# A change to a kernel

A Trainium2 kernel in raw Bass. Each change is traced through the code before it is run; then its result is given, and at the end why.

## The inputs

From the reference program:

~~~python
kernel_name = 'mk_adaln_d1_jaxref_r8_e8f9ed'
~~~

The reference program's inputs, by name, type and shape:

~~~text
L0_attn_x: float32 [8, 256, 128]
L0_attn_W_qkv: float32 [384, 128]
L0_attn_W_o: float32 [128, 128]
L0_ffn_W1: float32 [128, 512]
L0_ffn_b1: float32 [512]
L0_ffn_W2: float32 [512, 128]
L0_ffn_b2: float32 [128]
L0_ffn_ln_gamma: float32 [128]
L0_ffn_ln_beta: float32 [128]
L0_ffn_Wr: float32 [128, 8]
L0_ffn_br: float32 [8]
L0_c: float32 [8, 128]
L0_wmod: float32 [128, 768]
~~~

## The kernel

This version passes the check below. Parts that the changes do not touch are left out, as marked.

~~~python
from contextlib import ExitStack
import math
import numpy as np
import concourse.bass as bass
from concourse import mybir
F32 = mybir.dt.float32
BF16 = mybir.dt.bfloat16
U32 = mybir.dt.uint32
ALU = mybir.AluOpType
ACT = mybir.ActivationFunctionType
AX = mybir.AxisListType
P = 128
B, S, D = 8, 256, 128
NH, HD = 16, 8
NBLK = S // P
FF = 512
NC = FF // P
NE = 8
G = 4
# ... lines 20 to 26 left out
E_LAG = 5
AT_N1, AT_T, AT_QK, AT_SPLIT, AT_V = -10, -8, -7, -6, -5
AT_NMT = G
AT_OT, AT_Y = E_LAG + G + 1, E_LAG + G + 2
NBITS = 31
NEG = -1.0e30
EPS = 1e-5
ROTS = 4
K_STAT = int(P * FF * 0.1 / 2)
# ... lines 36 to 55 stand in the diff
B2_MASK_STEP = 23
F1_ORDER = (0, 2, 1, 3, 4, 5, 6, 7)
F1_LATE = F1_ORDER[2:]
F1_STEPS = {36: (0,), 37: (1,), 38: (2,), 39: (3,)}
# ... lines 60 to 66 stand in the diff
TOP, BOT = 0, 1
SIGNED_TOP = 2 * (P * FF - K_STAT) - P * FF
SIGNED_BOT = 2 * (K_STAT - 1) - HALF * ON_ACT
def adaln_block(nc, x, w_qkv, w_o, w1, b1, w2, b2, gamma, beta, wr, br, c, wmod,
                k_const, q_const, ident_c, parts_dram, rows_dram, thr_dram, out):
    with ExitStack() as ctx:
        def sb(name, shape, dt=F32):
            return ctx.enter_context(nc.sbuf_tensor(name, shape, dt))
        def sem(name):
            return ctx.enter_context(nc.semaphore(name))
        x_all = sb("x_all", [P, B, NBLK, D])
        ident = sb("ident", [P, P])
        mask5 = sb("mask5", [P, HG + 1, P], BF16)
        ones_b = sb("ones_b", [P, P], BF16)
# ... lines 81 to 94 left out
        vecs = sb("vecs", [NC + 3, P])
        cols = sb("cols", [P, NC + 3])
# ... lines 97 to 110 stand in the diff
        rs1 = sb("rs1", [P, B * NBLK])
        mhalf = sb("mhalf", [P, B * NBLK])
# ... lines 113 to 118 left out
        Vx = sb("Vx", [P, 4, NBLK, NH, 32])
# ... lines 120 to 130 left out
        cand = sb("cand", [P, 2], U32)
# ... lines 132 to 144 stand in the diff
        eul = sb("eul", [P, 4, NE])
# ... lines 146 to 149 left out
        hid = sb("hid", [P, 2, NC, 4 * P])
        yt = sb("yt", [P, 2, 4, D])
# ... lines 152 to 165 stand in the diff
        b2a = yt_flat[:, 0:D]
        banks = [ctx.enter_context(nc.psum_tensor(f"bank{i}", [P, 512], F32)) for i in range(8)]
        psS, psE, psO, psU, psQ, psX = banks[0:2], banks[2:4], banks[4], banks[5], banks[6], banks[7]
        bits_x = psX[:, B1_COLS - 8:B1_COLS - 6].bitcast(U32)
        x_in = [sem(f"x_in{b}") for b in range(B)]
        names = ["qkvw_in", "wo_in", "q0_done", "q0_hi", "q0_res", "q0_mid", "q0_split", "q0_written", "c_in", "ident_in", "wmod_in", "modrow_in", "wa_act", "wa_dve", "vec_in", "wa_in", "w1_in", "w2_in", "bc_in", "thr_out", "thr_in", "mask_set",
                 "pool_set", "half_set", "dve_set", "act_set", "pe_set",
                 "ln_stat", "var_done", "ln_rstd", "neg_mean", "n1_done", "t_done", "h1_done", "qk_done", "v_done", "v_out",
                 "hi_done", "res_done", "mid_done", "split_done", "s_done", "max_done", "nmT_done", "nm_split", "nmr_done", "nm_self",
# ... lines 175 to 188 stand in the diff
        mrow_in = [sem(f"mrow_in{i}") for i in range(2)]
        psF = (psS[0], psS[1], psQ, psE[0])
# ... lines 191 to 193 left out
        def batch_at(t, offset):
            k = t - offset
            return k // G if k % G == 0 and 0 <= k // G < B else None
# ... lines 197 to 203 left out
        SETS = {}
# ... lines 205 to 209 left out
        ACT_SETS = {name: k + 1 for k, name in enumerate(("c_e", "cols", "wrg", "beta", "cb", "cg"))}
        @block.sync
        def _(sp):
            def fixed_rows(r):
                sp.dma_start(Qs[R_PROD:R_S, r].rearrange("r h t -> r (h t)"), q_const).then_inc(const_in[r], 16)
                sp.dma_start(Ks[R_PROD:R_E, r].rearrange("r h t -> r (h t)"), k_const).then_inc(const_in[r], 16)
# ... lines 216 to 221 stand in the diff
            sp.dma_start(wa[0:HALF, :], w1.rearrange("(p r) f -> p (r f)", r=2)).then_inc(q["wa_in"], 16)
            sp.dma_start(wa[HALF:P, :], w2.rearrange("(p r) d -> p (r d)", r=8)).then_inc(q["wa_in"], 16)
            sp.dma_start(wmod_sb[:, 2 * D:6 * D], wmod[:, 2 * D:6 * D]).then_inc(q["modrow_in"], 16)
# ... lines 225 to 230 left out
            sp.dma_start(br_bc[:, :], br.partition_broadcast(P)).then_inc(q["vec_in"], 16)
            def bias_rows():
                sp.dma_start(b1_bc[:, :], b1.partition_broadcast(P)).then_inc(q["bc_in"], 16)
# ... lines 234 to 248 stand in the diff
                sp.wait_ge(q["split_done"], 1)
# ... lines 250 to 291 left out
# ... lines 292 to 313 stand in the diff
            for p in range(NPAIR - 1):
# ... lines 315 to 323 left out
        def _(gp):
            gp.memset(ones_b[:, :], 1.0).then_inc(q["pool_set"], 1)
            gp.memset(cand[:, :].bitcast(F32), 2.0 - 2.0 ** -23).then_inc(q["cand_done"], 1)
            gp.memset(mask5[:, 0:HG, :], 0.0).then_inc(q["pool_set"], 1)
# ... lines 328 to 333 stand in the diff
                gp.tensor_scalar(ve1[:, n0:n1_], mv1[:, n0:n1_, 1], EPS, None, op0=ALU.add).then_inc(q["pool_self"], 1)
                gp.tensor_scalar(nm1[:, n0:n1_], mv1[:, n0:n1_, 0], -1.0, None, op0=ALU.mult).then_inc(q["neg_mean"], 1)
# ... lines 336 to 348 left out
            def lower_parts(b):
# ... lines 350 to 355 left out
# ... lines 356 to 362 stand in the diff
                ks = slice(NBLK * batches[0], NBLK * (batches[-1] + 1))
                own[0] += 1
                gp.wait_ge(q[ready], batches[-1] + 1)
                gp.tensor_scalar(ve[:, ks], mv[:, ks, 1], EPS, None, op0=ALU.add).then_inc(q["pool_self"], 1)
                gp.wait_ge(q["pool_self"], own[0])
                gp.tensor_tensor(rs[:, ks], ve[:, ks], mhalf[:, ks], op=ALU.pow).then_inc(q[done], 1)
            def second_rstd(b):
# ... lines 370 to 405 stand in the diff
            for t in range(T_END):
# ... lines 407 to 422 left out
                b = batch_at(t, AT_SPLIT)
                if b is not None:
                    lower_parts(b)
                if 0 <= t - WO_STEP < B:
# ... lines 427 to 450 stand in the diff
# ... lines 451 to 458 left out
            def high_parts(b):
# ... lines 460 to 464 left out
                act.activation(part8[:, b % 2, 0:4:3, :], psQ.rearrange("p (a t) -> p a t", a=2),
                               ACT.Copy).then_inc(q["hi_done"], 1)
# ... lines 467 to 474 stand in the diff
                act.activation(Vx[:, b % 4, :, :, 0:HD],
                               psQ[:, 0:S].rearrange("p (i h d) -> p i h d", i=NBLK, h=NH),
# ... lines 477 to 500 left out
            def sign_count(n, col, width):
# ... lines 502 to 507 left out
                act.activation(scratch, wa[:, 0:width], ACT.Sign, bias=cand[:, col:col + 1].bitcast(F32),
                               scale=-(1.0 - 2.0 ** -24), accum_out=acc[:, col:col + 1]).then_inc(q["m_act"], 1)
            def c_act_h(p):
                act.wait_ge(q["h2T_psum"], p + 1)
# ... lines 512 to 518 stand in the diff
                    if n == 0 and ch == 0:
                        act.wait_ge(q["raw_act"], NC)
# ... lines 521 to 526 left out
                    if n == 1 and ch == 0:
                        act.wait_ge(q["b1p_done"], 1)
                    bias = b1p[:, ch:ch + 1] if w else cols[:, ch:ch + 1]
# ... lines 530 to 544 stand in the diff
# ... lines 545 to 553 left out
            for t in range(T_END):
# ... lines 555 to 576 left out
# ... lines 577 to 583 stand in the diff
                if n == 0:
                    act.wait_ge(q["f1_done"], ch + 1)
# ... lines 586 to 606 left out
        def _(pe):
            mm = nc.tensor.matmul
            tr = nc.tensor.transpose
            ones4 = ones_b[:, :].unsqueeze(1).broadcast_to([P, HG, P])
            def spare(k):
                for _ in range(k):
                    mm(psU.rearrange("p (a k) -> p a k", a=HG), ones_b[:, :], ones4, start=True, stop=True)
            pe.wait_ge(q["pool_set"], 1)
            spare(6)
# ... lines 616 to 622 stand in the diff
                last = mm(psE[0][:, j * B:(j + 1) * B], wmod_sb[:, j * D:(j + 1) * D], c_s[:, :], start=True, stop=True)
            last.then_inc(q["pe_set"], 1)
            def vectors():
                pe.wait_ge(q["vec_in"], 16 * 6)
                pe.wait_ge(q["dve_set"], SETS["wo"])
                tr(psO[:, 0:NC + 3], vecs[:, :], ident[0:NC + 3, 0:NC + 3]).then_inc(q["pe_set"], 1)
# ... lines 629 to 635 stand in the diff
                if b is None:
# ... lines 637 to 718 left out
            free_x = [None]
            def claim_x(reader):
                if free_x[0]:
# ... lines 722 to 750 stand in the diff
                    pe.wait_ge(q["max_done"], 3 * G * B)
                else:
                    pe.wait_ge(q["raw_dve"], 1)
                mm(bank[:, :], w1_sb[:, ch * P:(ch + 1) * P], h2T[:, n // 2], start=True, stop=True).then_inc(q["f1_done"], 1)
            def f1(n, chunks=range(NC)):
# ... lines 756 to 762 stand in the diff
                    if n != F1_LATE[0]:
                        pe.wait_ge(q["gelu_done"], 4 * F1_LATE[F1_LATE.index(n) - 1] + ch + 1)
                    elif ch < 3:
                        pe.wait_ge(q["raw_dve"], ch + 2)
                    else:
                        pe.wait_ge(q["exp_done"], 3 * G * B)
                    mm(psF[ch][:, :], wt[:, ch * P:(ch + 1) * P], h2T[:, p % 2], start=True, stop=True).then_inc(q["f1_done"], 1)
# ... lines 770 to 818 left out
            def values(b):
                pe.wait_ge(q["res_done"], b + 1)
                if b == 0:
                    pe.wait_ge(q["dve_set"], SETS["wv"])
                for i in range(NBLK):
# ... lines 824 to 841 stand in the diff
            spare(4)
# ... lines 843 to 845 left out
            for t in range(T_END):
# ... lines 847 to 851 left out
                if b is not None:
# ... lines 853 to 857 left out
                    for i in range(NBLK):
                        last = mm(psO[0:2 * NH, i * P:(i + 1) * P], nmHL[:, b % 2, i, :], mask5[:, HG, :], start=True, stop=True)
# ... lines 860 to 866 stand in the diff
                if t:
                    s_unit(t, 1)
# ... lines 869 to 874 stand in the diff
                s_unit(t, 2)
# ... lines 876 to 883 stand in the diff
                    claim_x((q["at_out"], b + 1))
                    pe.wait_ge(q["a_done"], G // 2 * (b + 1))
# ... lines 886 to 902 left out
                if b is not None:
# ... lines 904 to 920 stand in the diff
                        claim_x((q["b1p_done"], 1))
                if t in H_STEP:
# ... lines 923 to 932 stand in the diff
# ... lines 933 to 948 left out
        def _(v):
            ve = nc.vector
            own = [0]
            def then_self(inst):
                own[0] += 1
                inst.then_inc(q["dve_self"], 1)
                v.wait_ge(q["dve_self"], own[0])
            def absolute(dst, src):
                return ve.tensor_scalar(dst.bitcast(U32), src.bitcast(U32), 0x7FFFFFFF, None, op0=ALU.bitwise_and)
# ... lines 958 to 987 left out
            for i in range(NBLK):
# ... lines 989 to 998 stand in the diff
                              psS[0][:, P:2 * P].rearrange("p (h d) -> p h d", h=NH)))
            ds(ve.tensor_copy(wvT[:, :], psS[0][:, 2 * P:3 * P]))
            ln1(1)
            def first_split():
# ... lines 1003 to 1009 left out
                ve.tensor_tensor(part8[:, 0, 5], resid[:, 1], part8[:, 0, 4], op=ALU.subtract).then_inc(q["split_done"], 1)
# ... lines 1011 to 1025 stand in the diff
            def dve_counts(n):
# ... lines 1027 to 1061 left out
            def second_stats(b):
                v.wait_ge(q["x2_done"], b + 1)
                for i in range(NBLK):
                    last = ve.bn_stats(st1[:, NBLK * b + i, :], x_all[:, b, i, :])
                then_self(last)
# ... lines 1067 to 1102 stand in the diff
            def router_weights(p):
                v.wait_ge(q["ex_done"], p + 1)
                ve.tensor_reduce(esum[:, :], ex[:, :, :], axis=AX.X, op=ALU.add)
                then_self(ve.tensor_reduce(esum1[:, :], ex[:, :, 1:NE], axis=AX.X, op=ALU.add))
                then_self(ve.reciprocal(esum[:, :], esum[:, :]))
                ve.tensor_tensor(pr[:, p % 2, 0, :], ex[:, :, 0], esum[:, :], op=ALU.mult)
                then_self(ve.tensor_tensor(pr[:, p % 2, 1, :], esum1[:, :], esum[:, :], op=ALU.mult))
                if p:
                    v.wait_ge(q["ob_done"], p)
                for w in range(2):
                    last = ve.tensor_tensor(yt[:, w], (b2p_bc if w else b2_bc)[:, :].unsqueeze(1).broadcast_to([P, 4, D]),
                                            pr[:, p % 2, w, :].unsqueeze(2).broadcast_to([P, 4, D]), op=ALU.mult)
                then_self(last)
                then_self(ve.tensor_tensor(yt[:, 1], yt[:, 1], yt[:, 0], op=ALU.add))
            def combine(n):
# ... lines 1118 to 1124 left out
                for k, (bank, blocks) in enumerate(pieces):
# ... lines 1126 to 1132 left out
                    if w:
                        for i in blocks[::NBLK]:
# ... lines 1135 to 1140 stand in the diff
                        xp = x_all[:, 2 * p:2 * p + 2].rearrange("p b i d -> p (b i) d")
                        ve.tensor_tensor(ob[:, p % 2, bs], yt[:, 1, bs], xp[:, bs], op=ALU.add).then_inc(q["ob_done"], 1)
# ... lines 1143 to 1154 left out
            def tiers(low, high, w, dst, tmp, k, done):
                then_self(ve.tensor_scalar(tmp, high, float(k - 1), None, op0=ALU.is_le))
                then_self(ve.scalar_tensor_tensor(dst, low, float(k - 1), tmp, op0=ALU.is_le, op1=ALU.is_gt))
                then_self(ve.tensor_tensor(dst, dst, tmp, op=ALU.subtract))
                then_self(ve.scalar_tensor_tensor(dst, w, 0.8, dst, op0=ALU.mult, op1=ALU.mult))
                ve.tensor_tensor(dst, dst, w, op=ALU.add).then_inc(q[done], 1)
            def bias_sizes():
                v.wait_ge(q["bc_in"], 32)
                v.wait_ge(q["act_set"], ACT_SETS["cols"])
                absolute(colsa[:, :], cols[:, :])
# ... lines 1165 to 1171 stand in the diff
                    last = ve.tensor_scalar(b2m[:, k], b2a[:, :], colsa[:, NC:NC + 1], None, op0=op)
                last.then_inc(q["b2m_done"], 1)
# ... lines 1174 to 1197 left out
            for t in range(T_END):
# ... lines 1199 to 1214 left out
                b = batch_at(t, AT_SPLIT)
                if b is not None:
                    remainder(b)
                maxima(t, 2)
                if t == B1_USE:
                    perturb_b1()
                b = batch_at(t + 1, AT_NMT)
                if b is not None:
# ... lines 1223 to 1228 stand in the diff
                    pu = psU.rearrange("p (i h r) -> p i h r", i=NBLK, h=2 * HG)
# ... lines 1230 to 1232 left out
                        v.wait_ge(q["at_done"], b - 1)
# ... lines 1234 to 1254 stand in the diff
                    ln1(LN1_AT[t])
                if t == ROWS_STEP + 1:
                    router_constants()
                if t == SIZE_STEP:
                    bias_sizes()
                if t == B2_MASK_STEP:
                    b2_masks()
                flat = lambda a: a.rearrange("p c d -> p (c d)")
                if t == W1_STEP:
                    find_tiers("w1_in", w1_sb[:, :], w1p[:, :], thr[:, 0:1], thr[:, 1:2])
                if t == W1_STEP + 1:
# ... lines 1266 to 1268 left out
                if t == W2_STEP + 1:
# ... lines 1270 to 1283 stand in the diff
def bf16_bits(a):
# ... lines 1285 to 1287 left out
    sp = []
# ... lines 1289 to 1305 left out
def kernel(**inputs):
# ... lines 1307 to 1309 left out
    arrays = {f"in_{short}": np.ascontiguousarray(inputs[name]) for name, short in _INS}
# ... lines 1311 to 1317 stand in the diff
    adaln_block(nc, *args, parts, rows, thr, out)
    r = run_bass_kernel_spmd(nc, [arrays], core_ids=[0])
    return r.results[0]["out_0"]
~~~

## The check

Each version is built for the chip and then run in the instruction-level simulator with its race detector on. The run must end, and the outputs must be finite and agree with the reference within bounds. A version can fail by a data race, a semaphore race, a deadlock, NaN or inf, wrong values, a read of memory that it has not written, or a refusal by the build. The simulator fills memory that was never written with NaN and refuses most reads of bytes that still belong to an earlier tile.

## Change 1, to the kernel above

~~~diff
--- before.py
+++ after.py
@@ -36,20 +36,19 @@
 K_B1 = int(FF * 0.1 / 2)
 K_B2 = int(D * 0.1 / 2)
 SIGNS_STEP, VEC_STEP, ROWS_STEP, SIZE_STEP, BIAS_STEP, WO_STEP = 0, 0, 1, 7, 31, 7
-ROW_DMAS = 4
 T_END = AT_Y + G * (B - 1) + 1
 LN1_AT = {1: 3, 4: 4, 8: 5, 12: 6, 16: 7}
-AT_STAT2, AT_STAT3 = AT_Y + 1, AT_Y + 3
+AT_STAT2 = AT_Y
 LATE = 5
-RSTD2_AT = {AT_Y + G * b + 1: b for b in range(B - 1)}
+RSTD2_AT = {AT_Y + G * b + (b >= LATE): b for b in range(B - 1)}
 NORM2_AT = {AT_Y + G * b + 1 + (b >= LATE): b for b in range(B - 1)}
-H2_AT = {AT_Y + G * b + 2 + (b >= LATE): b for b in range(B - 1)}
-RSTD3_AT = {22: 0, 30: 1, 38: 2}
+MOMENT_STEP, SQUARE_STEP = 34, 32
 W1_STEP, W2_STEP = 33, 38
 SLOT = [t for t in range(-2, B * G) if t not in (23, 27, 31)]
-B1_AT, B1_USE = (8, 9, 12, 13, 16, 17, 18, 20), 27
-B1_RANKS = {21: (0,), 22: (1,), 23: (2, 3), 24: (4,), 25: (5,), 26: (6, 7)}
+B1_AT, B1_USE = (12, 16, 18, 20), 27
+B1_RANKS = {22: (0,), 24: (1,), 26: (2, 3)}
 B1_COLS = P * NC - 2 * NC
+MSQ_COLS = 4 * (NE + 1)
 FFN_STEP = E_LAG + B * G
 H_STEP = (25, 30)
 AHEAD = {26: (0, 0), 27: (0, 1), 28: (0, 2), 29: (0, 3), 31: (2, 0), 32: (2, 1), 33: (2, 2), 34: (2, 3)}
@@ -60,7 +59,7 @@
 NF = 4
 assert len(SLOT) == NBITS and SLOT[-1] < W1_STEP
 NPAIR = B // 2
-POOL_SETS = 9
+POOL_SETS = 10
 HALF_SETS = 12
 HALF = P // 2
 ON_ACT = FF
@@ -97,14 +96,15 @@
         colsa = sb("colsa", [P, NC + 3])
         b1p = sb("b1p", [P, NC])
         wr_sb = sb("wr_sb", [P, NE])
-        wrg = sb("wrg", [P, NE])
+        wrg = sb("wrg", [P, NE + 1])
         gsum = sb("gsum", [P, 2 * NE])
         c_in = sb("c_in", [B, D])
         c_t = sb("c_t", [P, B])
         c_e = sb("c_e", [P, B])
         c_s = sb("c_s", [P, B])
         modT = sb("modT", [P, 2, B])
-        rows_bc = sb("rows_bc", [P, B, 4, D])
+        mod2T = sb("mod2T", [P, 2, B])
+        rows_bc = sb("rows_bc", [P, B, 2, D])
         st1 = sb("st1", [P, B * NBLK, 6])
         mv1 = sb("mv1", [P, B * NBLK, 2])
         ve1 = sb("ve1", [P, B * NBLK])
@@ -132,13 +132,14 @@
         cur = sb("cur", [P, 2], U32)
         thr = sb("thr", [P, 4], U32)
         nm1 = sb("nm1", [P, B * NBLK])
-        n2 = sb("n2", [P, 4, D])
-        h2 = sb("h2", [P, NPAIR, 4, D])
+        n2 = sb("n2", [P, B * NBLK, D])
         h2T = sb("h2T", [P, 2, 4 * P])
-        mv3 = sb("mv3", [P, B * NBLK, 2])
-        ve3 = sb("ve3", [P, B * NBLK])
-        rs3 = sb("rs3", [P, B * NBLK])
-        lgT = sb("lgT", [NE, 4 * P])
+        sq = sb("sq", [P, 4 * P])
+        mean3 = sb("mean3", [P, 4])
+        msq3 = sb("msq3", [P, 4])
+        ve3 = sb("ve3", [P, 4 * NPAIR])
+        rs3 = sb("rs3", [P, 4 * NPAIR])
+        row_t = sb("row_t", [B, 2, D])
         lg = sb("lg", [P, 4, NE])
         lt = sb("lt", [P, 4, NE])
         ex = sb("ex", [P, 4, NE])
@@ -152,14 +153,15 @@
         ob = sb("ob", [P, 2, 4, D])
         b2t = sb("b2t", [P, D])
         b2m = sb("b2m", [P, 2, P], BF16)
-        rmask = hid.rearrange("p a c t -> p (a c t)").bitcast(BF16).rearrange("p (m k c t) -> p m k c t", m=2, k=2, c=NC)[:, 1]
+        rmask = hid.rearrange("p a c t -> p (a c t)").bitcast(BF16).rearrange("p (m k c t) -> p m k c t", m=2, k=2, c=NC)[:, 1, 0]
+        b1_over = sb("b1_over", [P, NC])
         rtmp = sb("rtmp", [P, NC])
         yt_flat = yt.rearrange("p a i d -> p (a i d)")
         ahead = [t[:, 0].rearrange("p h t -> p (h t)").bitcast(F32).rearrange("p (c t) -> p c t", c=NC) for t in (Qs, Ks)]
         wqkv_in = yt_flat[:, 0:3 * D].rearrange("p (j d) -> p j d", j=3)
         wo_in = yt_flat[:, 3 * D:4 * D]
         wmod_sb = ob.rearrange("p a i d -> p (a i d)")[:, 0:6 * D]
-        rows = lgT.rearrange("e (r d) -> e r d", r=4)
+        rows = row_t
         rowt = n2[0:B, 0:2, :]
         beta_w = n2[:, 2, :]
         b1a = b1_bc
@@ -175,14 +177,13 @@
                  "e_done", "exp_done", "sel_done", "pv_done", "u_done", "ut_done",
                  "rd_done", "a_done", "at_done", "at_out", "y_done", "x2_done", "rows_out",
                  "wog_done", "cand_done", "m_dve", "m_act",
-                 "tot_done", "cond_done", "ln2_stat", "ln2_rstd", "n2_done", "h2_done", "gate_in", "ln3_stat", "ln3_rstd",
+                 "tot_done", "cond_done", "ln2_stat", "ln2_rstd", "n2_done", "gate_in", "gb_in", "sq_done", "sq_sum", "ln3_var", "ln3_rstd",
                  "h2T_psum", "h2T_done", "lg_psum", "lg_read", "logit_done", "ex_done",
                  "f1_done", "raw_act", "raw_dve", "f2_done", "gelu_done", "y_read", "ob_done", "pert_done", "b1p_done",
                  "b1abs_done", "b1m_done", "b1rank", "b2m_done", "b2rank", "b2p_done", "dve_self", "pool_self", "act_self"]
         q = {n: sem(n) for n in names}
         part_w = [sem(f"part_w{i}") for i in range(2)]
         stack_in = [sem(f"stack_in{i}") for i in range(ROTS)]
-        rows_in = [sem(f"rows_in{i}") for i in range(ROW_DMAS)]
         const_in = [sem(f"const_in{i}") for i in range(ROTS)]
         group_in = [sem(f"group_in{i}") for i in range(2)]
         stored = [sem(f"stored{i}") for i in range(2)]
@@ -216,6 +217,7 @@
             def block_in(k):
                 sp.dma_start(x_all[:, k], x[k].rearrange("(i p) d -> p i d", p=P)).then_inc(x_in[k], 16)
             block_in(0)
+            sp.dma_start(c_in[:, :], c).then_inc(q["c_in"], 16)
             sp.dma_start(wmod_sb[:, 0:2 * D], wmod[:, 0:2 * D]).then_inc(q["wmod_in"], 16)
             block_in(1)
             sp.dma_start(wo_in[:, :], w_o).then_inc(q["wo_in"], 16)
@@ -234,15 +236,12 @@
                 sp.dma_start(b2_bc[:, :], b2.partition_broadcast(P)).then_inc(q["bc_in"], 16)
             def rows_to_dram():
                 sp.wait_ge(q["dve_set"], SETS["rows"])
-                sp.wait_ge(q["act_set"], ACT_SETS["cg"])
                 sp.dma_start(rows_dram, rows[:, :, :]).then_inc(q["rows_out"], 16)
             def gate_rows():
                 sp.wait_ge(q["rows_out"], 16)
                 sp.dma_start(rows_bc[:, :, 0, :], rows_dram[:, 0, :].partition_broadcast(P)).then_inc(q["gate_in"], 16)
-            def other_rows(i):
-                bs = slice(i * B // ROW_DMAS, (i + 1) * B // ROW_DMAS)
-                for b in range(bs.start, bs.stop):
-                    sp.dma_start(rows_bc[:, b, 1:4, :], rows_dram[b, 1:4, :].partition_broadcast(P)).then_inc(rows_in[i], 16)
+            def last_rows():
+                sp.dma_start(rows_bc[:, :, 1, :], rows_dram[:, 1, :].partition_broadcast(P)).then_inc(q["gb_in"], 16)
             def write_first():
                 sp.wait_ge(q["q0_split"], 1)
                 sp.dma_start(parts_dram[0, 0:3].rearrange("s p t -> p s t"), part8[:, 0, 0:3]).then_inc(q["q0_written"], 16)
@@ -292,22 +291,19 @@
             gate_rows()
             bias_rows()
             block_in(5)
-            other_rows(0)
             fixed_rows(3)
             write_parts(3)
             max_rows(1)
             stack(3)
             block_in(6)
             block_in(7)
-            other_rows(1)
             sp.dma_start(w1_sb[:, :], w1).then_inc(q["w1_in"], 16)
             sp.dma_start(w2_sb[:, :, :], w2.rearrange("(c p) d -> p c d", p=P)).then_inc(q["w2_in"], 16)
             for b in range(4, B):
                 write_parts(b)
                 max_rows(b - 2)
                 stack(b)
-                if b < 6:
-                    other_rows(b - 2)
+            last_rows()
             max_rows(B - 2)
             thresholds()
             max_rows(B - 1)
@@ -328,6 +324,8 @@
             gp.memset(mhalf[:, :], -0.5).then_inc(q["pool_set"], 1)
             for i in range(2):
                 gp.memset(Vx[:, i], 1.0).then_inc(q["pool_set"], 1)
+            gp.memset(beta_w[:, :], 1.0).then_inc(q["pool_set"], 1)
+            gp.memset(wrg[:, NE:NE + 1], 1.0 / D).then_inc(q["pool_set"], 1)
             own = [0]
             def rstd(n0, n1_, k):
                 gp.wait_ge(q["ln_stat"], k)
@@ -356,7 +354,7 @@
                 gp.tensor_tensor(part8[:, i, 2:6:3, :], resid[:, :, :], part8[:, i, 1:5:3, :], op=ALU.subtract).then_inc(q["split_done"], 1)
             def gate(b):
                 if b == 0:
-                    gp.wait_ge(q["pe_set"], 7)
+                    gp.wait_ge(q["pe_set"], 8)
                 gp.wait_ge(q["gate_in"], 16)
                 gp.tensor_tensor(woTg[:, b, :], woT[:, :], rows_bc[:, b, 0, :], op=ALU.mult).then_inc(q["wog_done"], 1)
             def deviation(ready, batches, ve, mv, rs, done):
@@ -370,36 +368,34 @@
                 deviation("ln2_stat", (b,), ve1, mv1, rs1, "ln2_rstd")
             def second_normal(b):
                 gp.wait_ge(q["ln2_rstd"], b + 1)
-                if b >= 2:
-                    gp.wait_ge(q["h2_done"], b - 1)
                 for i in range(NBLK):
                     k = NBLK * b + i
-                    last = gp.tensor_scalar(n2[:, NBLK * (b % 2) + i, :], x_all[:, b, i, :], mv1[:, k, 0:1], rs1[:, k:k + 1],
+                    last = gp.tensor_scalar(n2[:, k, :], x_all[:, b, i, :], mv1[:, k, 0:1], rs1[:, k:k + 1],
                                             op0=ALU.subtract, op1=ALU.mult)
                 last.then_inc(q["n2_done"], 1)
             def router_ln(p):
-                deviation("ln3_stat", (2 * p, 2 * p + 1), ve3, mv3, rs3, "ln3_rstd")
+                gp.wait_ge(q["ln3_var"], p + 1)
+                gp.tensor_tensor(rs3[:, 4 * p:4 * p + 4], ve3[:, 4 * p:4 * p + 4], mhalf[:, 0:4], op=ALU.pow).then_inc(q["ln3_rstd"], 1)
             def c_exp(p):
                 gp.wait_ge(q["logit_done"], p + 1)
                 gp.tensor_tensor(ex[:, :, :], eul[:, :, :], lg[:, :, :], op=ALU.pow).then_inc(q["ex_done"], 1)
-            gp.wait_ge(q["pool_set"], 5)
+            gp.memset(eul[:, :, :], math.e).then_inc(q["pool_set"], 1)
+            gp.wait_ge(q["pool_set"], POOL_SETS - 2)
             gp.wait_ge(q["var_done"], 1)
             gp.tensor_tensor(rs1[:, 0:NBLK], ve1[:, 0:NBLK], mhalf[:, 0:NBLK], op=ALU.pow).then_inc(q["ln_rstd"], 1)
             gp.wait_ge(q["n1_done"], 1)
+            for i in range(2, 4):
+                gp.memset(Vx[:, i], 1.0).then_inc(q["pool_set"], 1)
             gp.wait_ge(q["ident_in"], 16)
             gp.tensor_copy(mask5[:, HG, :], ident[:, :]).then_inc(q["mask_set"], 1)
             gp.affine_select(out=mask5[:, 0:HG, :], in_=mask5[:, 0:HG, :], compare_op=ALU.is_ge, fill=NEG, base=0,
                              pattern=[[0, HG], [-1, P]], channel_multiplier=1).then_inc(q["mask_set"], 1)
-            gp.memset(Vx[:, 2], 1.0).then_inc(q["pool_set"], 1)
             def bias_masks(i):
                 gp.wait_ge(q["b1abs_done"], 1)
-                gp.tensor_scalar(rmask[:, i % 2, i // 2], b1a[:, :], colsa[:, i // 2:i // 2 + 1], None,
-                                 op0=(ALU.is_gt, ALU.is_lt)[i % 2]).then_inc(q["b1m_done"], 1)
+                gp.tensor_scalar(rmask[:, i], b1a[:, :], colsa[:, i:i + 1], 0.0, op0=ALU.is_gt, op1=ALU.add,
+                                 accum_out=b1_over[:, i:i + 1]).then_inc(q["b1m_done"], 1)
             rstd(NBLK, 2 * NBLK, 2)
             normal(1)
-            gp.memset(Vx[:, 3], 1.0).then_inc(q["pool_set"], 1)
-            gp.memset(beta_w[:, :], 1.0).then_inc(q["pool_set"], 1)
-            gp.memset(eul[:, :, :], math.e).then_inc(q["pool_set"], 1)
             rstd(2 * NBLK, 3 * NBLK, 3)
             normal(2)
             lower_parts(1)
@@ -427,24 +423,22 @@
                     gate(t - WO_STEP)
                 if t in B1_AT:
                     bias_masks(B1_AT.index(t))
+                if t in NORM2_AT:
+                    second_normal(NORM2_AT[t])
                 if t in RSTD2_AT:
                     second_rstd(RSTD2_AT[t])
-                if t in NORM2_AT:
-                    second_normal(NORM2_AT[t])
-                if t in RSTD3_AT:
-                    router_ln(RSTD3_AT[t])
+                if t == MOMENT_STEP + 1:
+                    router_ln(0)
                 if t == FFN_STEP:
                     c_exp(0)
             second_rstd(B - 1)
             second_normal(B - 1)
             for p in range(1, NPAIR):
-                if p == NPAIR - 1:
-                    router_ln(p)
+                router_ln(p)
                 c_exp(p)
         @block.scalar
         def _(act):
             act.dma_start(ident[:, :], ident_c).then_inc(q["ident_in"], 16)
-            act.dma_start(c_in[:, :], c).then_inc(q["c_in"], 16)
             act.dma_start(wqkv_in[:, :, :], w_qkv.rearrange("(j p) d -> p j d", p=P)).then_inc(q["qkvw_in"], 16)
             act.wait_ge(q["pe_set"], 1)
             act.activation(c_e[:, :], psQ[:, 0:B], ACT.Exp, scale=-1.0).then_inc(q["act_set"], 1)
@@ -467,8 +461,6 @@
             def value_copy(b):
                 act.wait_ge(q["v_done"], b + 1)
                 if b == 0:
-                    act.wait_ge(q["pool_set"], 5)
-                if b == 1:
                     act.wait_ge(q["pool_set"], POOL_SETS)
                 if b >= 4:
                     act.wait_ge(q["pv_done"], G * (b - 3))
@@ -512,7 +504,11 @@
                 if p >= 2:
                     act.wait_ge(q["f1_done"], 4 * (F1_ORDER.index(2 * p - 3) + 1))
                     act.wait_ge(q["lg_psum"], p - 1)
-                act.activation(h2T[:, p % 2], (psE[1] if p >= 2 else psQ)[:, :], ACT.Copy).then_inc(q["h2T_done"], 1)
+                    act.wait_ge(q["sq_done"], p - 1)
+                for k in range(2):
+                    b = 2 * p + k
+                    act.activation(h2T[:, p % 2, S * k:S * (k + 1)], (psE[1] if p >= 2 else psQ)[:, S * k:S * (k + 1)], ACT.Identity,
+                                   scale=mod2T[:, 1, b:b + 1], bias=mod2T[:, 0, b:b + 1]).then_inc(q["h2T_done"], 1)
             def gelus(n, chunks=range(NC)):
                 p, w = n // 2, n % 2
                 for ch in chunks:
@@ -530,15 +526,15 @@
                     source = psF[ch][:, :] if n in F1_LATE else hid_of(n)[:, ch, :]
                     act.activation(hid_of(n)[:, ch, :], source, ACT.Gelu_apprx_tanh, bias=bias).then_inc(q["gelu_done"], 1)
             def vector_columns():
-                act.wait_ge(q["pe_set"], 6)
+                act.wait_ge(q["pe_set"], 7)
                 act.activation(cols[:, :], psO[:, 0:NC + 3], ACT.Copy).then_inc(q["act_set"], 1)
                 act.wait_ge(q["act_set"], ACT_SETS["cols"])
-                act.activation(wrg[:, :], wr_sb[:, :], ACT.Copy, scale=cols[:, NC + 1:NC + 2]).then_inc(q["act_set"], 1)
+                act.activation(wrg[:, 0:NE], wr_sb[:, :], ACT.Copy, scale=cols[:, NC + 1:NC + 2]).then_inc(q["act_set"], 1)
                 act.activation(woTg[:, 0, :], cols[:, NC + 2:NC + 3].broadcast_to([P, P]), ACT.Copy).then_inc(q["act_set"], 1)
-            def other_mod_rows():
-                act.wait_ge(q["dve_set"], SETS["sgn"])
-                act.activation(rows[:, 2, :], psE[1][0:B, 2 * D:3 * D], ACT.Identity, bias=1.0).then_inc(q["act_set"], 1)
-                act.activation(rows[:, 3, :], psE[1][0:B, D:2 * D], ACT.Copy).then_inc(q["act_set"], 1)
+            def other_modulation():
+                act.wait_ge(q["pe_set"], 6)
+                act.activation(mod2T[:, 0, :], psE[0][:, 0:B], ACT.Copy).then_inc(q["act_set"], 1)
+                act.activation(mod2T[:, 1, :], psE[0][:, B:2 * B], ACT.Identity, bias=1.0).then_inc(q["act_set"], 1)
             scaled(0)
             act.wait_ge(q["wa_in"], 32)
             act.activation(wa[:, 0:FF], wa[:, 0:FF], ACT.Abs).then_inc(q["wa_act"], 1)
@@ -577,7 +573,7 @@
                 if t == VEC_STEP:
                     vector_columns()
                 if t == ROWS_STEP:
-                    other_mod_rows()
+                    other_modulation()
                 if t - 1 in H_STEP:
                     c_act_h(H_STEP.index(t - 1))
                 n, ch = AHEAD.get(t - 1, (None, None))
@@ -616,7 +612,11 @@
             pe.wait_ge(q["c_in"], 16)
             pe.wait_ge(q["ident_in"], 16)
             tr(psQ[:, 0:B], c_in[:, :], ident[0:B, 0:B]).then_inc(q["pe_set"], 1)
-            spare(3)
+            spare(2)
+            pe.wait_ge(q["qkvw_in"], 16)
+            for j in range(3):
+                last = tr(psS[0][:, j * P:(j + 1) * P], wqkv_in[:, j, :], ident[:, :])
+            last.then_inc(q["pe_set"], 1)
             pe.wait_ge(q["dve_set"], SETS["silu"])
             pe.wait_ge(q["wmod_in"], 16)
             for j in range(2):
@@ -629,7 +629,7 @@
             def router_sums():
                 pe.wait_ge(q["pool_set"], POOL_SETS)
                 pe.wait_ge(q["act_set"], ACT_SETS["beta"])
-                mm(psO[:, 0:NE], beta_w[:, :], wrg[:, :], start=True, stop=True)
+                mm(psO[:, 0:NE], beta_w[:, :], wrg[:, 0:NE], start=True, stop=True)
                 mm(psO[:, NE:2 * NE], woTg[:, 0, :], wr_sb[:, :], start=True, stop=True).then_inc(q["pe_set"], 1)
             def s_unit(t, j):
                 b, g, m = lagged(t, 0)
@@ -722,29 +722,33 @@
                     pe.wait_ge(*free_x[0])
                 free_x[0] = reader
             def c_pe_h(p):
-                pe.wait_ge(q["h2_done"], 2 * p + 2)
+                pe.wait_ge(q["n2_done"], 2 * p + 2)
                 if p == 0:
                     pe.wait_ge(q["v_out"], B)
                 elif p == 1:
                     pe.wait_ge(q["raw_act"], NC)
                 else:
                     pe.wait_ge(q["exp_done"], 3 * G * B)
-                    pe.wait_ge(q["h2T_done"], p)
+                    pe.wait_ge(q["h2T_done"], 2 * p)
                 for i in range(4):
-                    last = tr((psE[1] if p >= 2 else psQ)[:, i * P:(i + 1) * P], h2[:, p, i, :], ident[:, :])
+                    last = tr((psE[1] if p >= 2 else psQ)[:, i * P:(i + 1) * P], n2[:, 4 * p + i, :], ident[:, :])
                 last.then_inc(q["h2T_psum"], 1)
             def c_pe_l(p):
-                pe.wait_ge(q["h2T_done"], p + 1)
+                pe.wait_ge(q["h2T_done"], 2 * (p + 1))
                 claim_x((q["lg_read"], p + 1))
                 for i in range(4):
-                    last = mm(psX[:, i * NE:(i + 1) * NE], h2T[:, p % 2, i * P:(i + 1) * P], wrg[:, :], start=True, stop=True)
+                    last = mm(psX[:, i * (NE + 1):(i + 1) * (NE + 1)], h2T[:, p % 2, i * P:(i + 1) * P], wrg[:, :], start=True, stop=True)
                 last.then_inc(q["lg_psum"], 1)
+                pe.wait_ge(q["sq_done"], p + 1)
+                for i in range(4):
+                    last = mm(psX[:, MSQ_COLS + i:MSQ_COLS + i + 1], sq[:, i * P:(i + 1) * P], wrg[:, NE:NE + 1], start=True, stop=True)
+                last.then_inc(q["sq_sum"], 1)
             def f1_ahead(n, ch):
                 bank = {(2, 1): psS[0], (2, 2): psS[1]}.get((n, ch), psQ)
                 if n == 0 and ch == 0:
                     pe.wait_ge(q["w1_in"], 16)
                 if ch == 0:
-                    pe.wait_ge(q["h2T_done"], n // 2 + 1)
+                    pe.wait_ge(q["h2T_done"], 2 * (n // 2 + 1))
                 elif n == 0:
                     pe.wait_ge(q["raw_act"], ch)
                 elif ch < 3:
@@ -756,7 +760,7 @@
                 p, w = n // 2, n % 2
                 wt = w1p if w else w1_sb
                 if w == 0:
-                    pe.wait_ge(q["h2T_done"], p + 1)
+                    pe.wait_ge(q["h2T_done"], 2 * (p + 1))
                 if n == 1:
                     pe.wait_ge(q["pert_done"], 1)
                 for ch in chunks:
@@ -824,18 +828,18 @@
                     last = mm(psQ[:, i * P:(i + 1) * P], h1T[:, b % 2, i * P:(i + 1) * P], wvT[:, :], start=True, stop=True)
                 last.then_inc(q["v_done"], 1)
             turned(0)
-            pe.wait_ge(q["qkvw_in"], 16)
-            for j in range(3):
-                last = tr(psS[0][:, j * P:(j + 1) * P], wqkv_in[:, j, :], ident[:, :])
-            last.then_inc(q["pe_set"], 1)
             spare(1)
             projected(0)
-            spare(4)
             pe.wait_ge(q["wo_in"], 16)
             tr(psO[:, 0:P], wo_in[:, :], ident[:, :]).then_inc(q["pe_set"], 1)
+            spare(4)
             values(0)
             pe.wait_ge(q["modrow_in"], 16)
             mm(psE[1][0:B, 0:512], c_s[:, :], wmod_sb[:, 2 * D:6 * D], start=True, stop=True).then_inc(q["pe_set"], 1)
+            pe.wait_ge(q["dve_set"], SETS["modT"])
+            for j in range(2):
+                last = mm(psE[0][:, j * B:(j + 1) * B], wmod_sb[:, (3 + j) * D:(4 + j) * D], c_s[:, :], start=True, stop=True)
+            last.then_inc(q["pe_set"], 1)
             turned(1)
             total(0)
             projected(1)
@@ -860,7 +864,7 @@
                     last.then_inc(q["nmT_done"], 1)
                 if t == 0:
                     s_unit(t, 1)
-                    spare(5)
+                    spare(2)
                 if n is not None and t < E_LAG:
                     total(n)
                     spare(2)
@@ -869,6 +873,8 @@
                 first = batch_at(t, AT_NMT) is not None
                 if n is not None and first and t >= E_LAG:
                     total(n)
+                if first and t in AHEAD and t >= B * G:
+                    f1_ahead(*AHEAD[t])
                 pv(t)
                 if n is not None and not first and t >= E_LAG:
                     total(n)
@@ -876,8 +882,10 @@
                 if t < E_LAG:
                     spare(4)
                 e_unit(t, 2)
-                if t in AHEAD and t >= B * G:
+                if t in AHEAD and t >= B * G and not first:
                     f1_ahead(*AHEAD[t])
+                if t in F1_STEPS:
+                    f1(1, F1_STEPS[t])
                 ut(t)
                 b = batch_at(t, AT_OT)
                 if b is not None:
@@ -904,17 +912,12 @@
                     values(b)
                 if t == VEC_STEP + 1:
                     router_sums()
-                if t == BIAS_STEP:
-                    pe.wait_ge(q["b2m_done"], 1)
-                    claim_x((q["b2p_done"], 1))
-                    mm(psX[:, 0:2 * P], ones_b[:, :], b2m.rearrange("p a d -> p (a d)"), start=True, stop=True).then_inc(q["b2rank"], 1)
                 if t in B1_RANKS:
-                    pe.wait_ge(q["b1m_done"], 2 * NC)
+                    pe.wait_ge(q["b1m_done"], NC)
                     pe.wait_ge(*free_x[0])
                     for m in B1_RANKS[t]:
-                        k, ch = divmod(m, NC)
                         for j in range(NC):
-                            last = mm(psX[:, B1_COLS + m:B1_COLS + m + 1], rmask[:, k, j, ch * P:(ch + 1) * P], ones_b[:, 0:1],
+                            last = mm(psX[:, B1_COLS + m:B1_COLS + m + 1], rmask[:, j, m * P:(m + 1) * P], ones_b[:, 0:1],
                                       start=(j == 0), stop=(j == NC - 1), skip_group_check=True)
                     last.then_inc(q["b1rank"], 1)
                     if t == B1_USE - 1:
@@ -923,10 +926,12 @@
                     c_pe_h(H_STEP.index(t))
                 if t in AHEAD and t < B * G:
                     f1_ahead(*AHEAD[t])
-                if t == FFN_STEP - 1:
+                if t == BIAS_STEP:
+                    pe.wait_ge(q["b2m_done"], 1)
+                    claim_x((q["b2p_done"], 1))
+                    mm(psX[:, 0:2 * P], ones_b[:, :], b2m.rearrange("p a d -> p (a d)"), start=True, stop=True).then_inc(q["b2rank"], 1)
+                if t == MOMENT_STEP - 1:
                     c_pe_l(0)
-                if t in F1_STEPS:
-                    f1(1, F1_STEPS[t])
             f2(0)
             c_pe_l(1)
             f1(3)
@@ -989,10 +994,9 @@
                 last = ve.tensor_scalar(n1[:, 0, i, :], x_all[:, 0, i, :], nm1[:, i:i + 1], rs1[:, i:i + 1],
                                         op0=ALU.add, op1=ALU.mult)
             last.then_inc(q["n1_done"], 1)
-            v.wait_ge(q["pe_set"], 2)
+            v.wait_ge(q["pe_set"], 3)
             ds(ve.tensor_copy(modT[:, 0, :], psE[0][:, 0:B]))
             ds(ve.tensor_scalar(modT[:, 1, :], psE[0][:, B:2 * B], 1.0, None, op0=ALU.add))
-            v.wait_ge(q["pe_set"], 3)
             ds(ve.tensor_scalar(wqkT[:, 0, :].rearrange("p (d h) -> p h d", d=HD),
                                 psS[0][:, 0:P].rearrange("p (h d) -> p h d", h=NH), float(HD) ** -0.5, None, op0=ALU.mult))
             ds(ve.tensor_copy(wqkT[:, 1, :].rearrange("p (d h) -> p h d", d=HD),
@@ -1011,15 +1015,15 @@
             pg = psE[1][0:B, :].rearrange("b (r d) -> b r d", r=4)
             def gate_sizes():
                 v.wait_ge(q["pe_set"], 5)
-                ds(absolute(rows[:, 0:2, :], pg[:, 0:4:3, :]))
+                ds(absolute(rows[:, :, :], pg[:, 0:4:3, :]))
                 v.wait_ge(q["dve_set"], SETS["absg"])
-                ds(ve.tensor_scalar(rows[:, 0:2, :], rows[:, 0:2, :], 0.25, None, op0=ALU.max))
+                ds(ve.tensor_scalar(rows[:, :, :], rows[:, :, :], 0.25, None, op0=ALU.max))
             def gate_signs():
                 ds(ve.tensor_scalar(rowt[:, :, :], pg[:, 0:4:3, :], 0.0, -2.0, op0=ALU.is_lt, op1=ALU.mult))
                 v.wait_ge(q["dve_set"], SETS["sgn"])
-                ds(ve.scalar_tensor_tensor(rows[:, 0:2, :], rowt[:, :, :], 1.0, rows[:, 0:2, :], op0=ALU.add, op1=ALU.mult))
+                ds(ve.scalar_tensor_tensor(rows[:, :, :], rowt[:, :, :], 1.0, rows[:, :, :], op0=ALU.add, op1=ALU.mult))
             def router_constants():
-                v.wait_ge(q["pe_set"], 7)
+                v.wait_ge(q["pe_set"], 8)
                 ds(ve.tensor_copy(gsum[:, 0:NE], psO[:, 0:NE]))
                 ds(ve.tensor_tensor(gsum[:, NE:2 * NE], psO[:, NE:2 * NE], br_bc[:, :], op=ALU.add))
                 v.wait_ge(q["pool_set"], POOL_SETS)
@@ -1067,36 +1071,27 @@
                 for i in range(NBLK):
                     last = ve.bn_aggr(mv1[:, NBLK * b + i, :], st1[:, NBLK * b + i, :])
                 last.then_inc(q["ln2_stat"], 1)
-            def second_use(b):
-                v.wait_ge(q["n2_done"], b + 1)
-                v.wait_ge(rows_in[b * ROW_DMAS // B], 32)
-                dst = h2[:, b // 2, NBLK * (b % 2):NBLK * (b % 2 + 1), :]
-                for r, src in ((2, n2[:, NBLK * (b % 2):NBLK * (b % 2 + 1), :]), (3, dst)):
-                    last = ve.tensor_tensor(dst, src, rows_bc[:, b, r, :].unsqueeze(1).broadcast_to([P, NBLK, D]),
-                                            op=ALU.mult if r == 2 else ALU.add)
-                    if r == 2:
-                        then_self(last)
-                last.then_inc(q["h2_done"], 1)
-            def router_stats(b):
-                v.wait_ge(q["h2_done"], b + 1)
-                for i in range(NBLK):
-                    last = ve.bn_stats(st1[:, NBLK * b + i, :], h2[:, b // 2, NBLK * (b % 2) + i, :])
-                then_self(last)
-                for i in range(NBLK):
-                    last = ve.bn_aggr(mv3[:, NBLK * b + i, :], st1[:, NBLK * b + i, :])
-                last.then_inc(q["ln3_stat"], 1)
+            def squares(p):
+                v.wait_ge(q["h2T_done"], 2 * (p + 1))
+                if p:
+                    v.wait_ge(q["sq_sum"], p)
+                ve.tensor_tensor(sq[:, :], h2T[:, p % 2], h2T[:, p % 2], op=ALU.mult).then_inc(q["sq_done"], 1)
+            e8 = lambda a: a.unsqueeze(2).broadcast_to([P, 4, NE])
+            g8 = lambda a: a.unsqueeze(1).broadcast_to([P, 4, NE])
+            def router_moments(p):
+                raw = psX[:, 0:4 * (NE + 1)].rearrange("p (i e) -> p i e", i=4)
+                v.wait_ge(q["lg_psum"], p + 1)
+                then_self(ve.tensor_copy(mean3[:, :], raw[:, :, NE]))
+                ve.tensor_tensor(msq3[:, :], mean3[:, :], mean3[:, :], op=ALU.mult)
+                then_self(ve.tensor_tensor(lt[:, :, :], e8(mean3[:, :]), g8(gsum[:, 0:NE]), op=ALU.mult))
+                v.wait_ge(q["sq_sum"], p + 1)
+                ve.scalar_tensor_tensor(ve3[:, 4 * p:4 * p + 4], psX[:, MSQ_COLS:MSQ_COLS + 4], EPS, msq3[:, :], op0=ALU.add,
+                                        op1=ALU.subtract).then_inc(q["ln3_var"], 1)
+                ve.tensor_tensor(lg[:, :, :], raw[:, :, 0:NE], lt[:, :, :], op=ALU.subtract).then_inc(q["lg_read"], 1)
             def router_logits(p):
-                ks = slice(4 * p, 4 * p + 4)
-                e8 = lambda a: a.unsqueeze(2).broadcast_to([P, 4, NE])
-                g8 = lambda a: a.unsqueeze(1).broadcast_to([P, 4, NE])
-                v.wait_ge(q["ln3_stat"], 2 * p + 2)
-                then_self(ve.tensor_tensor(lt[:, :, :], e8(mv3[:, ks, 0]), g8(gsum[:, 0:NE]), op=ALU.mult))
-                v.wait_ge(q["lg_psum"], p + 1)
-                ve.tensor_tensor(lg[:, :, :], psX[:, 0:4 * NE].rearrange("p (i e) -> p i e", i=4), lt[:, :, :],
-                                 op=ALU.subtract).then_inc(q["lg_read"], 1)
                 v.wait_ge(q["lg_read"], p + 1)
                 v.wait_ge(q["ln3_rstd"], p + 1)
-                then_self(ve.tensor_tensor(lg[:, :, :], lg[:, :, :], e8(rs3[:, ks]), op=ALU.mult))
+                then_self(ve.tensor_tensor(lg[:, :, :], lg[:, :, :], e8(rs3[:, 4 * p:4 * p + 4]), op=ALU.mult))
                 then_self(ve.tensor_tensor(lg[:, :, :], lg[:, :, :], g8(gsum[:, NE:2 * NE]), op=ALU.add))
                 then_self(ve.tensor_reduce(lmax[:, :], lg[:, :, :], axis=AX.X, op=ALU.max))
                 ve.tensor_tensor(lg[:, :, :], lg[:, :, :], e8(lmax[:, :]), op=ALU.subtract).then_inc(q["logit_done"], 1)
@@ -1135,6 +1130,8 @@
                             b = 2 * p + i // NBLK
                             last = ve.tensor_tensor(yt[:, 1, i:i + NBLK], yt[:, 1, i:i + NBLK],
                                                     rows_bc[:, b, 1, :].unsqueeze(1).broadcast_to([P, NBLK, D]), op=ALU.mult)
+                        if p == 0 and k == 0:
+                            v.wait_ge(q["gb_in"], 16)
                         if p >= 2 and k == 0:
                             v.wait_ge(stored[p % 2], 16 * (p // 2))
                         then_self(last)
@@ -1165,7 +1162,7 @@
                 absolute(b1a[:, :], b1_bc[:, :]).then_inc(q["b1abs_done"], 1)
             def perturb_b1():
                 v.wait_ge(q["b1rank"], len(B1_RANKS))
-                tiers(psX[:, B1_COLS:B1_COLS + NC], psX[:, B1_COLS + NC:B1_COLS + 2 * NC], cols[:, 0:NC], b1p[:, :], rtmp[:, :], K_B1, "b1p_done")
+                tiers(psX[:, B1_COLS:B1_COLS + NC], b1_over[:, :], cols[:, 0:NC], b1p[:, :], rtmp[:, :], K_B1, "b1p_done")
             def b2_masks():
                 then_self(absolute(b2a[:, :], b2_bc[:, :]))
                 for k, op in enumerate((ALU.is_gt, ALU.is_lt)):
@@ -1223,6 +1220,11 @@
                     split_maxima(b)
                 if t == FFN_STEP:
                     router_logits(0)
+                b = batch_at(t, AT_Y)
+                if b is not None:
+                    v.wait_ge(q["y_done"], b + 1)
+                    ve.tensor_tensor(x_all[:, b], x_all[:, b], psX[:, 0:S].rearrange("p (i d) -> p i d", i=NBLK),
+                                     op=ALU.add).then_inc(q["x2_done"], 1)
                 b, g, e = lagged(t, E_LAG + 1)
                 if b is not None and g % 2:
                     v.wait_ge(q["ut_done"], e + 1)
@@ -1234,21 +1236,9 @@
                     ve.tensor_tensor(A[:, b % 2, :, HG * HD * (g - 1):HG * HD * (g + 1)].rearrange("p i (h d) -> p i h d", h=2 * HG),
                                      pu[:, :, :, 0:HD], rden[:, :, :].unsqueeze(3).broadcast_to([P, NBLK, 2 * HG, HD]),
                                      op=ALU.mult).then_inc(q["a_done"], 1)
-                b = batch_at(t, AT_Y)
-                if b is not None:
-                    v.wait_ge(q["y_done"], b + 1)
-                    ve.tensor_tensor(x_all[:, b], x_all[:, b], psX[:, 0:S].rearrange("p (i d) -> p i d", i=NBLK),
-                                     op=ALU.add).then_inc(q["x2_done"], 1)
                 b = batch_at(t, AT_STAT2)
-                if t == AT_Y + G * (B - 1):
-                    second_stats(B - 1)
-                elif b is not None:
+                if b is not None:
                     second_stats(b)
-                if t in H2_AT:
-                    second_use(H2_AT[t])
-                b = batch_at(t, AT_STAT3)
-                if b is not None:
-                    router_stats(b)
                 if t == SIGNS_STEP:
                     gate_signs()
                 if t in LN1_AT:
@@ -1270,14 +1260,20 @@
                     perturb(flat(w2_sb), flat(w2p))
                 if t == BIAS_STEP + 1:
                     perturb_b2()
-            second_use(B - 1)
-            router_stats(B - 1)
+                if t == SQUARE_STEP:
+                    squares(0)
+                if t == MOMENT_STEP:
+                    router_moments(0)
             router_weights(0)
             for n in range(2 * NPAIR):
                 combine(n)
                 p = n // 2 + 1
-                if p < NPAIR:
-                    (router_weights if n % 2 else router_logits)(p)
+                if p < NPAIR and n % 2 == 0:
+                    squares(p)
+                    router_moments(p)
+                    router_logits(p)
+                elif p < NPAIR:
+                    router_weights(p)
 def slopes():
     start = 2 ** (-2 ** (-(math.log2(NH) - 3)))
     return np.asarray([start * start ** i for i in range(NH)], np.float32)
@@ -1311,7 +1307,7 @@
     arrays.update({f"in_{name}": a for name, a in constants().items()})
     args = [nc.dram_tensor(n, a.shape, mybir.dt.from_np(a.dtype), kind="ExternalInput").ap() for n, a in arrays.items()]
     parts = nc.dram_tensor("parts", [B, 8, P, S], BF16, kind="Internal").ap()
-    rows = nc.dram_tensor("rows_out", [B, 4, D], F32, kind="Internal").ap()
+    rows = nc.dram_tensor("rows_out", [B, 2, D], F32, kind="Internal").ap()
     thr = nc.dram_tensor("thr_out", [2, 2], mybir.dt.uint32, kind="Internal").ap()
     out = nc.dram_tensor("out_0", [B, S, D], F32, kind="ExternalOutput").ap()
     args = [a.bitcast(BF16) if a.dtype == mybir.dt.uint16 else a for a in args]
~~~

### Trace

1. The hunks, in order.
   - Constants: `AT_STAT2 = AT_Y`, new RSTD2/NORM2 steps, `B1_AT` cut to four, `MSQ_COLS` = 36, `POOL_SETS = 10`.
   - SBUF: `wrg` gains a column; `mod2T`, `sq`, `mean3`, `msq3`, `row_t`, `b1_over` are new; `n2` grows; `h2`, `mv3`, `lgT` go; `rows_bc` shrinks.
   - Semaphores: `gb_in`, `sq_done`, `sq_sum`, `ln3_var` in; `h2_done`, `ln3_stat`, `rows_in` out.
   - Sync: `c_in` moves here; `last_rows` replaces `other_rows`.
   - Pool: memsets reordered; masks count through `accum_out`; `router_ln` only does the power.
   - Scalar: modulation applied while `h2T` is copied out; `other_modulation` reads psE[0].
   - Tensor: wqkv transposes earlier, second modulation matmuls in psE[0], `c_pe_l` adds four matmuls in psX.
   - Vector: `squares`, `router_moments`, x2 add moved ahead of the attention division, new tail.

2. `pool_set`, counted by hand: ones_b 1, mask5 2, mhalf 3, Vx 0 and 1 make 5, `beta_w` 6, wrg column 7, `eul` 8. The Pool wait `POOL_SETS - 2` is 8. Vx 2 and 3 follow after `n1_done`, giving 10. `value_copy(0)` and `router_sums` wait for 10. `n1_done` comes from Vector work that needs `ln_rstd`, which Pool raises before this wait, and no cycle shows.

3. `pe_set`: c transpose 1, wqkv 2, modT 3, wo 4, mod rows 5, second modulation 6, vectors 7, router sums 8. The printed waits read 1, 3, 5, 6, 7, 8. Vector's merged wait of 3 covers both psS[0] and psE[0]. All of this agrees.

4. Does the second modulation overwrite psE[0] under Vector's modT copy? `pe.wait_ge(q["dve_set"], SETS["modT"])` stands before it. The table itself is left out. The ACT read follows `pe_set` 6 at t=1, while the E units lag by five steps. PE's `values(2)` at t=3 waits for `res_done` 3, which follows ACT's high parts of t=2. In-order ScalarE work then puts the read before any psE[0] reuse.

5. Are the modulation columns right? `wmod_sb` blocks 3 and 4 are the old `psE[1]` columns D:2D (shift) and 2D:3D (scale). `mod2T[:, 0]` is used as bias, and `mod2T[:, 1]`, with 1 added, as scale, per partition d of the transposed data. That matches the old rows 3 and 2. `h2T_done` now rises twice per pair, and its waits became `2 * (p + 1)` everywhere printed.

6. n2 aliases: `rowt` is blocks 0 and 1, `beta_w` block 2. `second_normal(0)` runs at t=12 and batch 1 at t=16. Pool passed `pe_set` 8 in `gate(0)` at t=7, so router_sums has read `beta_w`. The sign rows are read by Vector long before, and the gate path through `rows_out` and `gate_in` orders that.

7. Bias ranks: `rmask[p, i, f]` is |b1[f]| > |b1[iP+p]|. Summed over p by PE it gives the number below f; summed over f by `accum_out` it gives the number above. `tiers` receives exactly that low and high. `b1m_done` reaches NC=4, then `b1rank` reaches 3 = len(B1_RANKS), so `b1_over` is ordered through PE. The mask is bf16, the sum F32.

8. Moments: PE puts 4 blocks of 9 columns at psX 0..35, then squares at 36..39. The wrg column holds 1/128, so the mean and mean square are right. `ve3` is E[h²] + eps − mean², and Pool powers it to −0.5. `lt`, `mean3` and `msq3` sit behind `then_self` waits. `sq` reuse waits `sq_sum`, and `h2T` reuse waits `sq_done`. Values look sound.

9. Next, the order inside psX. PE:
   `last.then_inc(q["lg_psum"], 1)`
   `pe.wait_ge(q["sq_done"], p + 1)`
   then `mm(psX[:, MSQ_COLS + i:...], sq..., start=True, stop=True)` four times, then `sq_sum`.
   Vector:
   `v.wait_ge(q["lg_psum"], p + 1)`
   `then_self(ve.tensor_copy(mean3[:, :], raw[:, :, NE]))`
   and only after two more operations `v.wait_ge(q["sq_sum"], p + 1)`.
   `raw` is psX columns 0..35. Is anything making the copy wait for the square matmuls, or the reverse?

10. Trip p=0: `squares(0)` runs at t=32, `c_pe_l(0)` on PE at t=33, `router_moments(0)` at t=34. `sq_done` is already 1 when PE finishes the logits, unless Vector is late. PE increments `lg_psum` to 1 and goes straight into the square matmuls. Vector, if already waiting at t=34, starts the copy on that same increment. The step numbers order nothing by themselves.

11. Trip p=1: Vector does `squares(1)`, raising `sq_done` to 2, and goes directly to `lg_psum` ≥ 2. PE, after `f2(0)`, runs the four logits matmuls of `c_pe_l(1)`, raises `lg_psum` to 2, and passes `sq_done` ≥ 2 whenever the squares have finished. From then on, PE writes psX 36..39 while Vector reads psX 8, 17, 26, 35. `sq_sum` is awaited only after the copy. `claim_x` ran before the logits and waits for an earlier reader, so it cannot cover this. Trips 2 and 3 are the same.

12. Are the columns being disjoint enough? Both accesses cover all 128 partitions of one 2 KiB bank. The Trainium skill's PSUM page says a TensorE write and a VectorE read in one bank × quadrant at the same time raise `PSUM_COLLISION` even at disjoint columns, and that the hardware does not arbitrate. The kernel itself guards such cases: the b1 rank matmuls write columns 504 and up, yet take `pe.wait_ge(*free_x[0])` against readers of low columns. Here no such wait stands.

13. Remaining places. The x2 add moved ahead of the division at t=AT_Y: y(0) at t=11 needs `a_done` of units finished at t=9, so no cycle appears in the printed lines. `last_rows` is awaited by `gb_in` 16 at p=0, k=0; the row multiplication that reads `rows_bc[:, b, 1]` is printed just before that wait, under `if w:`, so it occurs at n=1, and the n=0 pass (p=0, k=0) has already taken the wait unless its surrounding branch, left out, says otherwise. PE's tail order past `f1(3)` is left out, so the place of `c_pe_l(2)` relative to `f2(2)` cannot be settled.

14. Weighing: counts, aliases and arithmetic agree. What stands open is the psX bank, written by PE's square matmuls while Vector's `mean3` copy reads it, with `sq_sum` waited for too late, in every pair. The forecast is a bank conflict reported as a data race; the hidden tail order is a lesser risk.

Verdict before the run: it fails with a data race (chance of passing: 30 in 100).

### Result

The version was refused by the build.

~~~text
AssertionError: tensor_scalar on nc.gpsimd: accum_out (TensorScalarCacheReduce) is a Vector-engine-only form (neuron-cc: NCC_IBIR766); use nc.vector.tensor_scalar
  line 1314, in kernel: adaln_block(nc, *args, parts, rows, thr, out)
  line 319, in adaln_block: @block.gpsimd
  line 425, in _: bias_masks(B1_AT.index(t))
  line 395, in bias_masks: gp.tensor_scalar(rmask[:, i], b1a[:, :], colsa[:, i:i + 1], 0.0, op0=ALU.is_gt, op1=ALU.add,
~~~

## Trying a fix

The message says that `tensor_scalar` on `nc.gpsimd` may not carry `accum_out`, a form for the Vector engine only. It names the call in `bias_masks`, which the change gave `op1=ALU.add` and `accum_out=b1_over[:, i:i + 1]` in place of the second family of masks. Step 7 accepted the arithmetic without asking which engine owns the form. A repair that keeps `b1_over` must still fill it with row counts. Pool can write the plain mask, and Vector can sum it in `perturb_b1`, after `b1rank` and before `b1p_done`, so only four masks remain. No other printed Pool call uses `accum_out`. The patch also mends a separate misplaced wait: step 13 misread the nesting, since `gb_in` is awaited inside `if w:` only after the multiplication that reads `rows_bc[:, b, 1, :]`.

~~~diff
--- before.py
+++ after.py
@@ -393,6 +393,5 @@
             def bias_masks(i):
                 gp.wait_ge(q["b1abs_done"], 1)
-                gp.tensor_scalar(rmask[:, i], b1a[:, :], colsa[:, i:i + 1], 0.0, op0=ALU.is_gt, op1=ALU.add,
-                                 accum_out=b1_over[:, i:i + 1]).then_inc(q["b1m_done"], 1)
+                gp.tensor_scalar(rmask[:, i], b1a[:, :], colsa[:, i:i + 1], None, op0=ALU.is_gt).then_inc(q["b1m_done"], 1)
             rstd(NBLK, 2 * NBLK, 2)
             normal(1)
@@ -1127,10 +1126,10 @@
                     v.wait_ge(q["y_read"], n + 1 + k)
                     if w:
+                        if p == 0 and k == 0:
+                            v.wait_ge(q["gb_in"], 16)
                         for i in blocks[::NBLK]:
                             b = 2 * p + i // NBLK
                             last = ve.tensor_tensor(yt[:, 1, i:i + NBLK], yt[:, 1, i:i + NBLK],
                                                     rows_bc[:, b, 1, :].unsqueeze(1).broadcast_to([P, NBLK, D]), op=ALU.mult)
-                        if p == 0 and k == 0:
-                            v.wait_ge(q["gb_in"], 16)
                         if p >= 2 and k == 0:
                             v.wait_ge(stored[p % 2], 16 * (p // 2))
@@ -1163,4 +1162,5 @@
             def perturb_b1():
                 v.wait_ge(q["b1rank"], len(B1_RANKS))
+                then_self(ve.tensor_reduce(b1_over[:, :], rmask[:, :, :], axis=AX.X, op=ALU.add))
                 tiers(psX[:, B1_COLS:B1_COLS + NC], b1_over[:, :], cols[:, 0:NC], b1p[:, :], rtmp[:, :], K_B1, "b1p_done")
             def b2_masks():
~~~

Pool keeps a form it already used. The reduction sums four rows of 512 ones and zeros into F32 exactly, and `then_self` orders it before `tiers`. The semaphore totals stay. `rmask` shares bytes with `hid`, so its later read must end before they are reused; `b1p_done` likely orders that. The earlier `gb_in` wait closes no cycle in the printed lines. The psX overlap of steps 9 to 12 remains and may be reported, as may something in left-out lines. Chance of passing: 66 in 100.

The patched version failed with a data race.

~~~text
PsumBankConflict: PSUM bank conflict (core 0): DVE READ(bank7) and the earlier PE WRITE(bank7) both use PSUM bank 7, partitions 0-31, and nothing orders them: the earlier instruction is PE instruction #1116 and engine DVE is only synchronized with PE instructions through #1112. Two engines may not access one 2048-byte PSUM bank within the same 32-partition quadrant at the same time, reads included and whether or not their bytes overlap (here partitions 0-127 on PE and 0-127 on DVE): the bank is one single-ported RAM per partition and the hardware does not arbitrate. On trn2 the NEFF runs to completion and NRT reports TRAINIUM_NC_ERROR_TYPE_PSUM_COLLISION (NRT_EXEC_COMPLETED_WITH_ERR, code 1004), a colliding read can return corrupted data and a colliding Activation or DVE write is mostly dropped; measured for every pairing of a PE write, an Activation read or write and a DVE read or write in one block, clean across quadrants and across banks. Order the two with a semaphore wait, or put them on different banks. (neuron-cc's scheduler fences such pairs, in a pass concourse does not run;
~~~

### A second try, on top of the first

The build refusal is gone, and the run now shows the fault it hid, found in steps 9 to 12. DVE's read of bank 7, which is `psX`, conflicts with PE instruction #1116, while DVE is synchronized with PE only through #1112. The gap of four equals the four square matmuls that `c_pe_l` issues after `lg_psum`. In `router_moments`, the `mean3` copy waits only for `lg_psum`, so it can read `raw` while PE writes from `MSQ_COLS` on; `sq_sum` is awaited too late. Disjoint columns do not help within one bank. A repair must order the first `psX` read after the last square matmul. The wait on `sq_sum` belongs before the copy. Delaying the squares instead would need another signal, since `lg_read` follows the `sq_sum` wait and would deadlock.

~~~diff
--- before.py
+++ after.py
@@ -1081,8 +1081,8 @@
                 raw = psX[:, 0:4 * (NE + 1)].rearrange("p (i e) -> p i e", i=4)
                 v.wait_ge(q["lg_psum"], p + 1)
+                v.wait_ge(q["sq_sum"], p + 1)
                 then_self(ve.tensor_copy(mean3[:, :], raw[:, :, NE]))
                 ve.tensor_tensor(msq3[:, :], mean3[:, :], mean3[:, :], op=ALU.mult)
                 then_self(ve.tensor_tensor(lt[:, :, :], e8(mean3[:, :]), g8(gsum[:, 0:NE]), op=ALU.mult))
-                v.wait_ge(q["sq_sum"], p + 1)
                 ve.scalar_tensor_tensor(ve3[:, 4 * p:4 * p + 4], psX[:, MSQ_COLS:MSQ_COLS + 4], EPS, msq3[:, :], op0=ALU.add,
                                         op1=ALU.subtract).then_inc(q["ln3_var"], 1)
~~~

All three `psX` reads of `router_moments` now follow the last square matmul, and the next claim waits for `lg_read`, raised by the last of those reads. No cycle arises: PE needs only `sq_done`, which `squares(p)` raises earlier in Vector's own order. Counts are unchanged. The run may still meet a later conflict, such as the reuse of `hid` or the left-out tail order on PE, but the printed lines show none. Chance of passing: 78 in 100.

The patched version passed the check.

The run bears out both repairs together: Vector fills `b1_over`, and the `psX` reads follow `sq_sum`; the patched version was not run on a chip. The patch cures the conflict. It gives up the overlap of the copy, `msq3` and `lt` with PE's square matmuls, and Pool's counting. The kept `lg_psum` wait is now redundant. No run tested the `gb_in` move alone. "The semaphore totals stay" is false: the new `then_self` adds one to `dve_self`. "A repair must order the first `psX` read after the last square matmul" is too strict: holding the squares back until the reads are done, or putting them in a bank that is free at that time, would also remove the conflict.

## Why change 1 failed

The first rule comes from the build message: on `tensor_scalar`, `accum_out` belongs to Vector alone. The assertion falls at the first call of `bias_masks`, t=12 and i=0, so order, semaphores and values play no part, and nothing of that version reaches a chip. Before the change, Pool wrote plain `is_gt` and `is_lt` masks, and PE counted both.

The second rule is the one that step 12 took from the Trainium skill's PSUM page: two engines need an order for one bank and quadrant even at disjoint columns. Before the change, `lg_psum` was enough, because it followed the last matmul of `c_pe_l`. The four added matmuls come after it, so only `sq_sum` marks the end of PE's writes.

The trace in hindsight. Step 7 visited the place of the refusal and went wrong: "summed over f by `accum_out`" was taken as arithmetic, and the engine was never tested. The printed `gp.` prefix beside `accum_out=` showed it.

Steps 9 to 12 found the second fault. The build refusal hid it, and the first patched run reported it as a bank conflict. The verdict named a data race, but the version as handed over never reached a run.

Step 13 is false about `gb_in`. That wait stands inside `if w:`, after the multiplication that reads `rows_bc[:, b, 1, :]`, so the n=0 pass cannot take it, and for n=1, k=0 it follows the read. The patched version puts it before the read. No run reported this place.

Step 1 is false in a detail without effect here: it lists new NORM2 steps, but the diff leaves the `NORM2_AT` line unchanged; of the two only `RSTD2_AT` changes. Step 5 is also false in a detail without effect: not every printed `h2T_done` wait became `2 * (p + 1)`, since `c_pe_h` waits for `2 * p`, the right count for the pair before.

To carry over. When a change adds `accum_out` to an existing instruction, check that the engine on which it is issued has the accumulator form before checking sums and semaphores. When a change adds matmuls to a PSUM bank after the increment that its reader awaits, order the two: let the reader wait for an increment on the last of them, or hold them until the reader is done, or put them in another bank.
